# A change to a kernel

A Trainium2 kernel in raw Bass. Each change is traced through the code before it is run; then its result is given, and at the end why.

## The inputs

From the reference program:

~~~python
kernel_name = 'mk_adaln_d2_jaxref_r8_079e14'
~~~

The reference program's inputs, by name, type and shape:

~~~text
L0_attn_x: float32 [16, 512, 128]
L0_attn_A: float32 [128, 16, 16]
L0_attn_Bp: float32 [128, 16]
L0_attn_Cp: float32 [128, 16]
L0_attn_Dp: float32 [128]
L0_attn_Wg: float32 [128, 128]
L0_attn_bg: float32 [128]
L0_attn_gamma: float32 [128]
L0_attn_beta: float32 [128]
L0_ffn_gate_w: float32 [128, 8]
L0_ffn_gate_b: float32 [8]
L0_ffn_expert_w: float32 [8, 128, 128]
L0_ffn_expert_b: float32 [8, 128]
L0_c: float32 [16, 128]
L0_wmod: float32 [128, 768]
L1_attn_Wq: float32 [128, 128]
L1_attn_bq: float32 [128]
L1_attn_Wk: float32 [128, 128]
L1_attn_bk: float32 [128]
L1_attn_Wv: float32 [128, 128]
L1_attn_bv: float32 [128]
L1_attn_Wo: float32 [128, 128]
L1_attn_bo: float32 [128]
L1_ffn_norm_scale: float32 [128]
L1_ffn_gate_w: float32 [128, 8]
L1_ffn_gate_b: float32 [8]
L1_ffn_mlp1_w: float32 [8, 128, 512]
L1_ffn_mlp1_b: float32 [8, 512]
L1_ffn_mlp2_w: float32 [8, 256, 128]
L1_ffn_mlp2_b: float32 [8, 128]
L1_c: float32 [16, 128]
L1_wmod: float32 [128, 768]
~~~

## The kernel

This version passes the check below. Parts that the changes do not touch are left out, as marked.

~~~python
from contextlib import ExitStack
import concourse.bass as bass
from concourse import mybir
from concourse.alu_op_type import AluOpType as ALU
F32 = mybir.dt.float32
BF16 = mybir.dt.bfloat16
I32 = mybir.dt.int32
U32 = mybir.dt.uint32
ACT = mybir.ActivationFunctionType
AX = mybir.AxisListType
P = 128
D = 128
C = 4
N = 16
R = 8
# ... lines 16 to 18 left out
E = 8
I2 = 512
U = 4
EPS = 1e-5
# ... lines 23 to 28 left out
ROWS = ("ga_gamma", "ga_beta", "cb1", "sb1", "gb1")
def build(nc, a, out):
    B = a["x"].shape[0]
    NI = B // U
    TILES = B * C
    rows_dram = nc.dram_tensor("rows_dram", [B, len(ROWS) * D], F32).ap()
    taps_dram = nc.dram_tensor("taps_dram", [D, 2 * P], F32)
    ctx = ExitStack()
    names_used = []
    with ctx:
        def sb(name, shape, dt=F32, scope=ctx):
            names_used.append(name)
            return scope.enter_context(nc.sbuf_tensor(f"{name}_{len(names_used)}", shape, dt))
        phase_sems = []
        passed = nc.alloc_semaphore(name="passed")
        def sem(name):
            phase_sems.append(nc.alloc_semaphore(name=name))
            return phase_sems[-1]
        def hold(eng, semaphore, value, i=None):
            eng.wait_ge(semaphore, value)
            eng.sem_inc(passed, 1)
        def wait(eng, semaphore, value):
            eng.wait_ge(semaphore, value)
# ... lines 52 to 58 left out
        def k(name, parts=P):
            at, width = CON[name]
            return con[0:parts, at:at + width]
        ident = k("ident")
        def ps3(j):
            return ps[:, 3 * j:3 * j + 3, :].rearrange("p k n -> p (k n)")
        x_tok = sb("x_tok", [P, TILES, D])
# ... lines 66 to 71 stand in the diff
        toep = [sb(f"toep{u}", [P, R, P], scope=ssm) for u in range(U)]
        wg = sb("wg", [P, D], scope=ssm)
        bg = sb("bg", [P, 1], scope=ssm)
        with ExitStack() as sc:
# ... lines 76 to 125 left out
            s_rows = sem("s_rows")
# ... lines 127 to 161 left out
            with nc.Block() as block:
                @block.sync
                def _(sp):
# ... lines 165 to 171 left out
                    def load(b):
                        sp.dma_start(x_tok[:, b * C:(b + 1) * C, :], a["x"][b].rearrange("(c p) d -> p c d", p=P)).then_inc(s_x[b // U], 16)
# ... lines 174 to 178 left out
                    for j, name in enumerate(("gamma", "beta")):
                        sp.dma_start(vecs[:, j, :], a[name].partition_broadcast(B)).then_inc(s_par, 16)
# ... lines 181 to 187 left out
                    sp.wait_ge(s_rows, 1)
                    sp.dma_start(rows_dram, rowv[:, :, :].rearrange("b j d -> b (j d)")).then_inc(s_rout, 16)
# ... lines 190 to 198 left out
                def _(pool):
                    nc.gpsimd.memset(cbd[:, :, :], 0.0).then_inc(s_zero, 1)
                    nc.gpsimd.memset(dcol[:, :], 0.0).then_inc(s_zero, 1)
                    nc.gpsimd.memset(taps[:, :, 0:P], 0.0).then_inc(s_zero, 1)
                    nc.gpsimd.memset(states_of[:, :, CARRY, :], 0.0).then_inc(s_zero, 1)
                    def roots(i):
                        ts = slice(i * NT1, (i + 1) * NT1)
                        pool.wait_ge(s_mv, i + 1)
                        nc.gpsimd.tensor_scalar(rstd[:, ts], mv[:, ts, 1], EPS, None, ALU.add).then_inc(s_ve, 1)
                        pool.wait_ge(s_ve, i + 1)
                        nc.gpsimd.tensor_tensor(rstd[:, ts], rstd[:, ts], k("minus_half"), ALU.pow).then_inc(s_rs, 1)
                    pool.wait_ge(s_con, 16)
                    for i in range(NI):
                        roots(i)
                @block.vector
                def _(dve):
                    seen = [0]
                    def statistics(many):
                        for t in range(seen[0], seen[0] + many):
                            if t % NT1 == 0:
                                dve.wait_ge(s_x[t // NT1], 16 * U)
                            last = nc.vector.bn_stats(st[:, t, :], x_tok[:, t, :])
                        last.then_inc(s_st, many)
                        dve.wait_ge(s_st, seen[0] + many)
                        for t in range(seen[0], seen[0] + many):
                            last = nc.vector.bn_aggr(mv[:, t, :], st[:, t, :])
                            if t % NT1 == NT1 - 1:
                                last.then_inc(s_mv, 1)
                        seen[0] += many
# ... lines 228 to 249 left out
                    def gate_step(n):
# ... lines 251 to 271 left out
                        if n == 4:
                            nc.vector.tensor_scalar(mod_t[:, GA_BO, :], mod_t[:, GA1, :], bo[:, :], None, ALU.mult)
                            nc.vector.tensor_tensor(rowv[:, 0, :], ga0[:, :], vecs[:, 0, :], ALU.mult)
                            nc.vector.tensor_tensor(rowv[:, 1, :], ga0[:, :], vecs[:, 1, :], ALU.mult).then_inc(s_rows, 1)
# ... lines 276 to 287 left out
                    for lv in range(LEVELS):
                        m = 1 << lv
                        for q in range(FOURS):
# ... lines 291 to 303 left out
                            if slot == 17:
                                dve.wait_ge(s_zero, 1)
                                nc.vector.tensor_tensor(cbd[:, :, 0:R], ccol[:, :].unsqueeze(2).to_broadcast([P, G, R]),
                                                        k("group_of").unsqueeze(1).to_broadcast([P, G, R]), ALU.mult).then_inc(s_cbd, 1)
# ... lines 308 to 337 left out
                def _(act):
# ... lines 339 to 403 left out
                def _(pe):
# ... lines 405 to 496 left out
        with ExitStack() as sc:
# ... lines 498 to 509 left out
            s_c1 = [sem(f"p2_carry_product{j}") for j in range(2)]
            s_c2 = [sem(f"p2_carried{j}") for j in range(2)]
            s_cb = sem("p2_carry_spread")
# ... lines 513 to 518 stand in the diff
                      carried0=s_c2[0], carried1=s_c2[1], spread=s_cb, out_ps=s_y, kept=s_yc)
            class Group:
                def __init__(self, eng, i):
                    self.eng, self.i, self.made = eng, i, {}
                def value(self, per, k):
                    if isinstance(self.i, int):
                        return self.i * per + k
                    if (per, k) not in self.made:
                        self.made[per, k] = self.eng.snap(self.i * per + k)
# ... lines 528 to 530 left out
                def done(self, name, v):
                    if self.exists(v):
                        self.eng.wait_ge(s2[name], self.value(U, v + 1))
                def channels(self, v, first=0, many=R):
                    at = (self.i * U + v) * R + first
                    return xg[:, at:at + many, :] if isinstance(self.i, int) else xg[:, bass.ds(at, many), :]
            def groups(eng, body, back=0):
                for i in range(G // U):
# ... lines 539 to 546 stand in the diff
                            src = bass.AP(taps_dram, (g.i * U + v) * (R * 2 * P) + 1, [[1, P], [2 * P, R], [1, P]])
                            sp.dma_start(toep[v][:, :, :], src).then_inc(s_toep[v], 16)
                    groups(sp, body)
                    for u in range(U):
                        sp.wait_ge(s_toep[u], 16 * (G // U - 1))
                @block.scalar
                def _(act):
                    def body(g, steps):
                        for v in steps:
                            if g.exists(v - 4):
                                g.done("out_ps", v - 4)
                                nc.scalar.activation(g.channels(v - 4), ps[:, 4 + v % U, 0:R * TS].rearrange("p (r t) -> p r t", r=R), ACT.Copy).then_inc(s_yc, 1)
                    groups(act, body, back=4)
                @block.vector
                def _(dve):
# ... lines 562 to 566 left out
                    def body(g, steps):
                        for v in steps:
# ... lines 569 to 580 left out
                            if g.exists(v - 2):
# ... lines 582 to 584 left out
                                for c in range(1, C):
                                    src = by_chunk(ends[u][:, :], c - 1)
# ... lines 587 to 593 left out
                def _(pe):
# ... lines 595 to 625 left out
                                                                g.channels(v - 3, r, 1), start=False, stop=(r == R - 1))
                                last.then_inc(s_y, 1)
# ... lines 628 to 638 stand in the diff
            ebf = sb("ebf", [K3, D], scope=sc)
            ebr = sb("ebr", [K3, D], scope=sc)
            ebh = sb("ebh", [K3, D], BF16, scope=sc)
            ebx = sb("ebx", [K3, D], BF16, scope=sc)
# ... lines 643 to 649 stand in the diff
            xn = [sb(f"xn{w}", [P, C, D], scope=sc) for w in range(2)]
            f_t = [sb(f"f_t{w}", [P, C * P], scope=sc) for w in range(W)]
# ... lines 652 to 656 left out
            top = sb("top", [P, C, 8], scope=sc)
            idx = sb("idx", [P, C, 8], U32, scope=sc)
# ... lines 659 to 664 stand in the diff
            down = sb("down", [P, E], scope=sc)
            hot = sb("hot", [P, C, K3], scope=sc)
            TURN, BACK, LOGIT, HOT = 2, 3, 4, 5
            names = ("weights", "split", "y_mean", "x_mean", "mean2", "y_sum", "y_sq", "y_ve", "y_rs", "y_shift", "y_normed", "gamma", "beta", "joined",
                     "x_sum", "x_sq", "x_ve", "x_rs", "x_shift", "normed", "turned", "feat", "lg_ps", "equal", "down", "lg", "max", "idx", "idf", "hot",
                     "hot_ps", "hot_b", "masked", "product", "moe_t", "moe_ps", "added", "sum2", "sq2", "ve2", "rs2", "shift2")
            s = {nm: sem(f"moe_{nm}") for nm in names}
            s_rows = [sem(f"moe_rows{w}") for w in range(W)]
# ... lines 673 to 675 left out
            def tiles(ap, w):
                return ap[:, w * C:(w + 1) * C]
# ... lines 678 to 681 left out
            def done(eng, name, w):
                if exists(w):
                    eng.wait_ge(s[name], w + 1)
# ... lines 685 to 690 stand in the diff
                    eng.wait_ge(s[name], w * E + e + 1)
            with nc.Block() as block:
                @block.sync
                def _(sp):
# ... lines 695 to 702 stand in the diff
                        sp.dma_start(ebf[j * E:(j + 1) * E, :], a["eb0"]).then_inc(s["weights"], 16)
                    sp.dma_start(ew0[:, :, :], a["ew0"]).then_inc(s["weights"], 16)
# ... lines 705 to 711 stand in the diff
                        landed(sp, s_wide, w - W)
                        sp.dma_start(hot_dram[w % W], hot_b[w % W][0:E, :]).then_inc(s_kept[w % W], 16)
                    def spread(w):
                        expert(sp, "masked", w - W, E - 1)
                        landed(sp, s_kept, w)
                        sp.dma_start(wide[w % W][:, :, :], hot_dram[w % W].partition_broadcast(P)).then_inc(s_wide[w % W], 16)
                    load_ahead(0)
                    load_ahead(1)
                    for w in range(B):
                        load_ahead(w + 2)
# ... lines 722 to 728 stand in the diff
                    def means(w, summed, total, shift, mean):
                        if exists(w):
                            done(pool, summed, w)
                            nc.gpsimd.tensor_scalar(tiles(shift, w), tiles(total, w), 1.0 / D, None, ALU.mult).then_inc(s[mean], 1)
                    def scales(w, found, squares, rs, shift, mean, ve, made, shifted):
                        if exists(w):
                            done(pool, found, w)
                            nc.gpsimd.tensor_scalar(tiles(rs, w), tiles(squares, w), 1.0 / D ** 3, EPS, ALU.mult, ALU.add).then_inc(s[ve], 1)
                            done(pool, ve, w)
                            nc.gpsimd.tensor_tensor(tiles(rs, w), tiles(rs, w), k("minus_half")[:, 0:C], ALU.pow).then_inc(s[made], 1)
                            done(pool, made, w)
                            done(pool, mean, w)
                            nc.gpsimd.tensor_tensor(tiles(shift, w), tiles(shift, w), tiles(rs, w), ALU.mult).then_inc(s[shifted], 1)
                    def moments_mean(w):
                        done(pool, "y_sq", w)
                        nc.gpsimd.tensor_scalar(tiles(shift_y, w), moments[:, w * C:(w + 1) * C, 0], -1.0, None, ALU.mult).then_inc(s["y_mean"], 1)
                    def moments_scale(w):
                        done(pool, "y_sq", w)
                        nc.gpsimd.tensor_scalar(tiles(rs_y, w), moments[:, w * C:(w + 1) * C, 1], 1.0, EPS, ALU.mult, ALU.add).then_inc(s["y_ve"], 1)
                        done(pool, "y_ve", w)
                        nc.gpsimd.tensor_tensor(tiles(rs_y, w), tiles(rs_y, w), k("minus_half")[:, 0:C], ALU.pow).then_inc(s["y_rs"], 1)
# ... lines 750 to 755 stand in the diff
                        means(w, "x_sum", sum_x, shift_x, "x_mean")
                    def mean_2(w):
                        means(w, "sum2", sum_2, shift2, "mean2")
                    def scale_y(w):
                        scales(w, "y_sq", sq_y, rs_y, shift_y, "y_mean", "y_ve", "y_rs", "y_shift")
                    def scale_x(w):
                        scales(w, "x_sq", sq_x, rs_x, shift_x, "x_mean", "x_ve", "x_rs", "x_shift")
                    def scale_2(w):
# ... lines 764 to 773 stand in the diff
                    mean_y(10); scale_y(10); mean_2(2); scale_2(2); beta(10); mean_x(9); scale_x(9); mean_y(11); scale_y(11); mean_2(3)
                    scale_2(3); beta(11); mean_x(10); scale_x(10); mean_y(12); scale_y(12); mean_2(4); scale_2(4); beta(12); mean_x(11)
                    scale_x(11); mean_y(13); scale_y(13); mean_2(5); scale_2(5); beta(13); mean_x(12); scale_x(12); mean_y(14)
                    scale_y(14); mean_2(6); scale_2(6); beta(14); mean_x(13); scale_x(13); mean_y(15); scale_y(15); mean_2(7); scale_2(7)
                    beta(15); mean_x(14); scale_x(14); mean_2(8); scale_2(8); mean_x(15); scale_x(15); mean_2(9); scale_2(9); mean_2(10)
                    mean_2(11); mean_2(12); scale_2(10); scale_2(11); scale_2(12); mean_2(13); mean_2(14); scale_2(13); scale_2(14)
                    mean_2(15); scale_2(15)
                @block.scalar
                def _(act):
# ... lines 783 to 791 left out
                    def norm_y(w):
                        if exists(w):
                            done(act, "y_shift", w)
                            done(act, "joined", w - 2)
                            for c in range(C):
                                t = w * C + c
                                last = nc.scalar.activation(yn[w % 2][:, c, :], features_of(t), ACT.Identity, bias=shift_y[:, t:t + 1],
                                                            scale=rs_y[:, t:t + 1])
                            last.then_inc(s["y_normed"], 1)
                    def norm_x(w):
                        if exists(w):
                            done(act, "x_shift", w)
                            done(act, "turned", w - 2)
                            for c in range(C):
                                t = w * C + c
                                last = nc.scalar.activation(xn[w % 2][:, c, :], x_tok[:, t, :], ACT.Identity, bias=shift_x[:, t:t + 1],
                                                            scale=rs_x[:, t:t + 1])
                            last.then_inc(s["normed"], 1)
                    def feat(w):
                        if exists(w):
                            done(act, "turned", w)
                            expert(act, "masked", w - W, E - 1)
                            nc.scalar.activation(f_t[w % W][:, :], ps[:, TURN, :], ACT.Identity, bias=mod_t[:, SB0, w:w + 1],
                                                 scale=mod_t[:, CB0, w:w + 1]).then_inc(s["feat"], 1)
                    def hot_half(w):
                        if exists(w):
                            done(act, "hot_ps", w)
                            landed(act, s_kept, w - W)
                            nc.scalar.activation(hot_b[w % W][:, :], ps[0:K3, HOT, :], ACT.Copy).then_inc(s["hot_b"], 1)
# ... lines 821 to 825 left out
                    def squares_y(w):
                        squares(w, "y_sum", sum_y, sq_y, features_of, "y_sq", 0)
                    def squares_x(w):
# ... lines 829 to 836 stand in the diff
                    squares_x(8); scaled(3); feat(7); squares_y(10); norm_x(8); squares_2(2); norm_y(10); hot_half(6); squares_x(9)
                    scaled(4); feat(8); squares_y(11); norm_x(9); squares_2(3); norm_y(11); hot_half(7); squares_x(10); scaled(5); feat(9)
                    squares_y(12); norm_x(10); squares_2(4); norm_y(12); hot_half(8); squares_x(11); scaled(6); feat(10); squares_y(13)
                    norm_x(11); squares_2(5); norm_y(13); hot_half(9); squares_x(12); scaled(7); feat(11); squares_y(14); norm_x(12)
                    squares_2(6); norm_y(14); hot_half(10); squares_x(13); scaled(8); feat(12); squares_y(15); norm_x(13); squares_2(7)
                    norm_y(15); hot_half(11); squares_x(14); scaled(9); feat(13); norm_x(14); squares_2(8); hot_half(12); squares_x(15)
                    scaled(10); feat(14); norm_x(15); hot_half(13); squares_2(9); scaled(11); feat(15); hot_half(14); squares_2(10)
                    squares_2(11); hot_half(15); scaled(12); scaled(13); squares_2(12); scaled(14); squares_2(13); scaled(15)
                    squares_2(14); squares_2(15)
                @block.vector
                def _(dve):
                    def statistics(w):
                        for c in range(C):
                            last = nc.vector.bn_stats(halves[:, c, :], features_of(w * C + c))
                        last.then_inc(s["y_sum"], 1)
                        done(dve, "y_sum", w)
                        for c in range(C):
                            last = nc.vector.bn_aggr(moments[:, w * C + c, :], halves[:, c, :])
                        last.then_inc(s["y_sq"], 1)
                        done(dve, "y_sq", w)
                    def sum_features(w):
# ... lines 858 to 872 stand in the diff
                            done(dve, "joined", w)
                            nc.vector.tensor_reduce(tiles(sum_x, w), tiles(x_tok, w), AX.X, ALU.add, negate=True).then_inc(s["x_sum"], 1)
                    def best(w):
                        if exists(w):
                            done(dve, "lg_ps", w)
                            nc.vector.tensor_tensor(logit[:, :, :], ps[:, LOGIT, 0:C * E].rearrange("p (t e) -> p t e", e=E),
                                                    gb0[:, :, :].to_broadcast([P, C, E]), ALU.add).then_inc(s["lg"], 1)
                            done(dve, "lg", w)
                            nc.vector.tensor_reduce(largest[:, :], logit[:, :, :], AX.X, ALU.max).then_inc(s["max"], 1)
                            done(dve, "max", w)
                            nc.vector.tensor_tensor(equal[:, :, :], logit[:, :, :], largest[:, :].unsqueeze(2).to_broadcast([P, C, E]), ALU.is_equal).then_inc(s["equal"], 1)
                            done(dve, "equal", w)
                            nc.vector.tensor_tensor(equal[:, :, :], equal[:, :, :], down[:, :].unsqueeze(1).to_broadcast([P, C, E]), ALU.mult).then_inc(s["idx"], 1)
                            done(dve, "idx", w)
                            nc.vector.tensor_reduce(lowest[:, :], equal[:, :, :], AX.X, ALU.max).then_inc(s["idf"], 1)
                            done(dve, "idf", w)
                            done(dve, "hot_ps", w - 1)
                            nc.vector.tensor_tensor(hot[:, :, :].rearrange("p t (j e) -> p t j e", e=E),
                                                    down[:, :].unsqueeze(1).unsqueeze(1).to_broadcast([P, C, 3, E]),
                                                    lowest[:, :].unsqueeze(2).unsqueeze(3).to_broadcast([P, C, 3, E]), ALU.is_equal).then_inc(s["hot"], 1)
                    def added(w):
                        if exists(w):
                            done(dve, "moe_ps", w)
                            nc.vector.tensor_tensor(tiles(x_tok, w), tiles(x_tok, w), ps[:, BACK, :].rearrange("p (c d) -> p c d", c=C), ALU.add).then_inc(s["added"], 1)
                    def sum_x2(w):
                        if exists(w):
                            done(dve, "added", w)
# ... lines 900 to 907 stand in the diff
                        nc.vector.tensor_scalar(which[:, :], which[:, :], 1.0, None, ALU.min).then_inc(s["split"], 1)
                        dve.wait_ge(s["split"], 3)
                        for j in range(2):
                            nc.vector.tensor_copy(ebh[:, :], ebf[:, :]).then_inc(s["split"], 1)
                            dve.wait_ge(s["split"], 3 * j + 4)
                            nc.vector.tensor_scalar(ebr[:, :], ebh[:, :], which[:, j:j + 1], None, ALU.mult).then_inc(s["split"], 1)
                            dve.wait_ge(s["split"], 3 * j + 5)
                            nc.vector.tensor_tensor(ebf[:, :], ebf[:, :], ebr[:, :], ALU.subtract).then_inc(s["split"], 1)
                            dve.wait_ge(s["split"], 3 * j + 6)
                        nc.vector.tensor_copy(ebx[:, :], ebf[:, :]).then_inc(s["split"], 1)
                    def mask(w, e):
                        if e == 0:
# ... lines 920 to 928 stand in the diff
                    mask(2, 2); mask(2, 3); mask(2, 4); mask(2, 5); mask(2, 6); joined(7); added(1); sum_x1(7); mask(2, 7); mask(3, 0)
                    sum_features(9); mask(3, 1); gamma(8); mask(3, 2); sum_x2(1); mask(3, 3); best(5); mask(3, 4); joined(8); mask(3, 5)
                    added(2); mask(3, 6); sum_x1(8); mask(3, 7); mask(4, 0); sum_features(10); mask(4, 1); gamma(9); mask(4, 2); sum_x2(2)
                    mask(4, 3); best(6); mask(4, 4); joined(9); mask(4, 5); added(3); mask(4, 6); sum_x1(9); mask(4, 7); mask(5, 0)
                    sum_features(11); mask(5, 1); gamma(10); mask(5, 2); sum_x2(3); mask(5, 3); best(7); mask(5, 4); joined(10)
                    mask(5, 5); added(4); mask(5, 6); sum_x1(10); mask(5, 7); mask(6, 0); sum_features(12); mask(6, 1); gamma(11)
                    mask(6, 2); sum_x2(4); mask(6, 3); best(8); mask(6, 4); joined(11); mask(6, 5); added(5); mask(6, 6); sum_x1(11)
                    mask(6, 7); mask(7, 0); sum_features(13); mask(7, 1); gamma(12); mask(7, 2); sum_x2(5); mask(7, 3); best(9)
# ... lines 937 to 949 left out
                def _(pe):
# ... lines 951 to 1011 left out
                    product(13, 5); product(13, 6); turn_back(12); product(13, 7); bias(14); product(14, 0); product(14, 1)
                    product(14, 2); product(14, 3); product(14, 4); product(14, 5); product(14, 6); product(14, 7); bias(15)
# ... lines 1014 to 1019 stand in the diff
        S = 2
        SP = S * P
# ... lines 1022 to 1026 left out
        room = xg[:, :, :].rearrange("p d t -> p (d t)") if D * TILES >= E * WB + 2 * E * D else sb("room", [P, E * WB + 2 * E * D])
        w1b1 = room[:, 0:E * WB]
        V = 8
        GT = 4
# ... lines 1031 to 1052 left out
        with ExitStack() as sc:
# ... lines 1054 to 1070 left out
            W = 4
            PB = 8
            KB = 3
            rows = [sb(f"rows{u}", [P, 3, D], scope=sc) for u in range(W)]
# ... lines 1075 to 1125 left out
            s_rows = [sem(f"p3_rows{u}") for u in range(W)]
# ... lines 1127 to 1167 left out
            class Tiles:
# ... lines 1169 to 1178 left out
                def done(self, name, v, alone=False):
                    if self.exists(v):
                        (hold if alone else wait)(self.eng, m[name], self.value(V, v + 1))
                def landed(self, sems, v, per=1):
                    if self.exists(v):
                        wait(self.eng, sems[v % V], self.value(16 * per, 16 * per * (v // V) + 16 * per))
                def grouped(self, name, v, per=1, k=1, alone=False):
                    if self.exists(v):
                        (hold if alone else wait)(self.eng, m[name], self.value(per * V // GT, per * (v // GT) + k))
# ... lines 1188 to 1202 left out
            def need(eng, name, count):
                if count > seen.get((eng, name), 0):
                    eng.wait_ge(s[name], count)
# ... lines 1206 to 1218 left out
            with nc.Block() as block:
                @block.sync
                def _(sp):
                    sp.dma_start(bkf[:, :], a["bqkv"][D:QK].partition_broadcast(3)).then_inc(s["first"], 16)
                    sp.dma_start(wqkv[:, :], a["Wqkv_t"]).then_inc(s["first"], 16)
                    sp.dma_start(b2f, a["b2"].rearrange("e d -> (e d)").partition_broadcast(3)).then_inc(m["bias"], 16)
# ... lines 1225 to 1235 left out
                    sp.dma_start(gb[:, 0, :], a["gb1"].partition_broadcast(P)).then_inc(s["weights"], 16)
                    def load(w):
                        sp.dma_start(rows[w % W][:, :, :], rows_dram[w:w + 1, 2 * D:5 * D].rearrange("o (j d) -> (o j) d", d=D).partition_broadcast(P)).then_inc(
                            s_rows[w % W], 16)
# ... lines 1240 to 1246 left out
                    sp.dma_start(number[:, :], a["numbers"][0:BT].partition_broadcast(P)).then_inc(s["experts"], 16)
# ... lines 1248 to 1251 left out
                    for u in range(W):
                        sp.wait_ge(s_rows[u], 16 * (B // W))
# ... lines 1254 to 1264 left out
                    def body(t, steps):
# ... lines 1266 to 1270 left out
                        if isinstance(t.i, int) and t.i == 0:
                            sp.dma_start(gates[:, :, :], rows_dram[:, 4 * D:5 * D].partition_broadcast(P)).then_inc(s_gate, 16)
# ... lines 1273 to 1287 left out
                def _(pool):
# ... lines 1289 to 1343 left out
                def _(act):
# ... lines 1345 to 1367 left out
                    def payload(w):
                        if exists(w):
# ... lines 1370 to 1374 left out
                            nc.scalar.activation(pay[w % PB][:, :, D:D + 1], place[:, :].unsqueeze(2), ACT.Copy, bias=float(2 * C * P * w)).then_inc(s["pay"], 1)
# ... lines 1376 to 1459 left out
                    def feat(w):
                        if exists(w):
                            need(act, "turned", w + 1)
                            need(act, "k_ps", w - 1)
                            need(act, "q_ps", w - 1)
                            need(act, "v_ps", w - 1)
                            nc.scalar.activation(f_t[w % 2][:, :], ps[:, X_TURN, :], ACT.Identity, bias=mod_t[:, SA1, w:w + 1],
                                                 scale=mod_t[:, CA1, w:w + 1]).then_inc(s["feat"], 1)
# ... lines 1468 to 1563 left out
                    for b in range(B):
                        act.wait_ge(s_total, b + 1)
                        act.dma_start(out[b].rearrange("(c p) d -> p c d", p=P), x_tok[:, b * C:(b + 1) * C, :]).then_inc(s_done, 16)
                    act.wait_ge(s_done, 16 * B)
                @block.vector
                def _(dve):
# ... lines 1570 to 1586 left out
                    nc.vector.tensor_copy(bk3[0:3, :, :], bkf[:, :].unsqueeze(1).to_broadcast([3, C, D])).then_inc(s["split"], 1)
# ... lines 1588 to 1604 left out
                    nc.vector.tensor_copy(earlier[:, :], k("before"))
# ... lines 1606 to 1609 left out
                    nc.vector.tensor_scalar(slot0[:, :], k("iota"), float(CAP), None, ALU.mult).then_inc(s["init"], 1)
# ... lines 1611 to 1691 left out
                    def modulated(w):
                        if exists(w):
                            dve.wait_ge(s_rows[w % W], 16 * (w // W) + 16)
                            need(dve, "normed", w + 1)
                            nc.vector.tensor_tensor(h4[w % 2][:, :, :], h4[w % 2][:, :, :], rows[w % W][:, 0:1, :].to_broadcast([P, C, D]), ALU.mult).then_inc(s["cb"], 1)
                            need(dve, "cb", w + 1)
                            nc.vector.tensor_tensor(h4[w % 2][:, :, :], h4[w % 2][:, :, :], rows[w % W][:, 1:2, :].to_broadcast([P, C, D]), ALU.add).then_inc(s["h4"], 1)
                    def gated(w):
                        if exists(w):
                            need(dve, "h4", w + 1)
                            need(dve, "x4", w - 1)
                            nc.vector.tensor_tensor(gx[w % 2][:, :, :], h4[w % 2][:, :, :], rows[w % W][:, 2:3, :].to_broadcast([P, C, D]), ALU.mult).then_inc(s["gx"], 1)
# ... lines 1704 to 1707 left out
                    def logits(w):
                        if exists(w):
                            need(dve, "lg_back", w + 1)
                            need(dve, "idx", w)
                            nc.vector.tensor_tensor(logit[:, :, :], ps[:, LOGIT, 0:P].rearrange("p (t e) -> p t e", t=C)[:, :, 0:E],
                                                    gb[:, :, :].to_broadcast([P, C, E]), ALU.add).then_inc(s["lg"], 1)
# ... lines 1714 to 1719 left out
                    def chosen(w):
                        if exists(w):
# ... lines 1722 to 1732 left out
                            nc.vector.tensor_tensor(hot[:, :, :, :], k("iota").unsqueeze(1).unsqueeze(1).to_broadcast([P, 2, C, E]),
                                                    idf[:, :, :].unsqueeze(3).to_broadcast([P, 2, C, E]), ALU.is_equal).then_inc(s["hot"], 1)
# ... lines 1735 to 1745 left out
                    def ranked(w):
                        if exists(w):
                            need(dve, "rank_ps", w + 1)
                            need(dve, "sel", w)
                            nc.vector.tensor_tensor(rank[:, :, :], ps[:, RANK, 0:C * E].rearrange("p (e t) -> p t e", e=E),
                                                    slot0[:, :].unsqueeze(1).to_broadcast([P, C, E]), ALU.add).then_inc(s["rank"], 1)
                    def placed(w):
                        if exists(w):
                            need(dve, "rank", w + 1)
                            need(dve, "pos", w)
                            nc.vector.tensor_tensor(sel[:, :, :, :], hot[:, :, :, :], rank[:, :, :].unsqueeze(1).to_broadcast([P, 2, C, E]), ALU.mult).then_inc(s["sel"], 1)
# ... lines 1757 to 1768 left out
                    def numbers():
# ... lines 1770 to 1772 left out
                        nc.vector.tensor_scalar(beside[:, :, 0], number[:, :], float(SP), float(2 * TILES * P), ALU.mult, ALU.add).then_inc(s["beside"], 1)
# ... lines 1774 to 1844 left out
                    def weights_and_places(t, v):
                        gs_, tiles = slice(v, v + GT), t.at(v, GT)
# ... lines 1847 to 1859 left out
                        nc.vector.tensor_tensor(own[:, 1, gs_, :], own[:, 1, gs_, :], surplus[:, tiles].unsqueeze(2).to_broadcast([P, GT, S]), ALU.max).then_inc(m["own"], 1)
                        t.grouped("own", v, 4, 3)
                        nc.vector.tensor_tensor(own[:, 1, gs_, :], own[:, 1, gs_, :], beside[:, tiles, :], ALU.min).then_inc(m["own"], 1)
# ... lines 1863 to 1892 left out
                    def scaled(b):
                        dve.wait_ge(s_sum, b + 1)
                        nc.vector.tensor_tensor(part[b % Q][:, :, 1, :], part[b % Q][:, :, 0, :], gates[:, b:b + 1, :].to_broadcast([P, C, D]), ALU.mult).then_inc(s_scaled, 1)
                    def total(b):
                        dve.wait_ge(s_scaled, b + 1)
                        xs = x_tok[:, b * C:(b + 1) * C, :]
                        nc.vector.tensor_tensor(xs, xs, part[b % Q][:, :, 1, :], ALU.add).then_inc(s_total, 1)
# ... lines 1900 to 1905 left out
                def _(pe):
# ... lines 1907 to 2203 left out
def constants():
    import numpy as np
    q = np.arange(P)
    parts = dict(
        ident=np.eye(P),
        upto=q[:, None] <= q[None],
        before=q[:, None] < q[None],
# ... lines 2211 to 2213 left out
        iota=np.broadcast_to(np.arange(E), (P, E)),
# ... lines 2215 to 2217 left out
        minus_half=np.full((P, 16), -0.5))
    return np.concatenate([parts[name] for name in CON], 1).astype(np.float32)
def layouts(i):
# ... lines 2221 to 2225 left out
    tiles = i["L0_attn_x"].shape[0] * C
    return dict(
# ... lines 2228 to 2233 left out
        gamma=i["L0_attn_gamma"], beta=i["L0_attn_beta"], bo=i["L1_attn_bo"][:, None],
# ... lines 2235 to 2256 left out
~~~

## The check

Each version is built for the chip and then run in the instruction-level simulator with its race detector on. The run must end, and the outputs must be finite and agree with the reference within bounds. A version can fail by a data race, a semaphore race, a deadlock, NaN or inf, wrong values, a read of memory that it has not written, or a refusal by the build. The simulator fills memory that was never written with NaN and refuses most reads of bytes that still belong to an earlier tile. The race detector takes semaphore waits and drains, with what follows from them, as order. Queue order serves between TensorE's matmuls and transposes, except in the row-tile case below; on another engine it does not order a compute instruction's write after an earlier compute instruction's read, whatever the distance. It also counts as data races, when nothing orders them, two engines on one PSUM bank and 32-partition quadrant, reads included; two matmuls from different row tiles of one tiling mode into one bank and quadrant; and two Pool instructions in which different Q7 cores both read or both write the same 16 partitions, the cores being counted from each operand's start partition. A wait on an engine's compute instruction covers its earlier compute instructions. Most reads of SBUF or PSUM bytes last written under another tensor's name are refused, padding included.

## Change 1, to the kernel above

~~~diff
--- before.py
+++ after.py
@@ -66,6 +66,11 @@
         xg = sb("xg", [P, D, TILES])
         mod_t = sb("mod_t", [P, 9, B])
         SA0, CA0, SB0, CB0, GB0, SA1, CA1, GA1, GA_BO = range(9)
+        W = 4
+        rs2 = sb("rs2", [P, TILES])
+        shift2 = sb("shift2", [P, TILES])
+        front = ExitStack()
+        rows = [sb(f"rows{w}", [P, 2, D], scope=front) for w in range(W)]
         ssm = ExitStack()
         states_of = sb("states_of", [P, G, 3, P], scope=ssm)
         TO_STATE, CARRY, TO_OUT = range(3)
@@ -513,6 +518,8 @@
             s_y = sem("p2_outputs")
             s_yc = sem("p2_outputs_kept")
             s_z = sem("p2_cleared")
+            s_ahead = sem("p2_rows_ahead")
+            s_offset = sem("p2_offsets_added")
             def by_chunk(ap, c):
                 return ap.rearrange("p (b c) -> p b c", c=C)[:, :, c]
             s2 = dict(ends_ps=s_e, masked=s_em, ends=s_er, carry_ps0=s_c1[0], carry_ps1=s_c1[1],
@@ -539,8 +546,18 @@
                     body(Group(eng, i), range(U))
                 body(Group(eng, G // U), range(back))
             with nc.Block() as block:
+                @block.gpsimd
+                def _(pool):
+                    pool.wait_ge(s_ahead, W * 16)
+                    for w in range(W):
+                        xs = x_tok[:, w * C:(w + 1) * C, :]
+                        nc.gpsimd.tensor_tensor(xs, xs, rows[w][:, 1:2, :].to_broadcast([P, C, D]), ALU.add).then_inc(s_offset, 1)
+                    pool.wait_ge(s_offset, W)
                 @block.sync
                 def _(sp):
+                    for w in range(W):
+                        src = rows_dram[w:w + 1, 0:2 * D]
+                        sp.dma_start(rows[w][:, :, :], src.rearrange("o (j d) -> (o j) d", d=D).partition_broadcast(P)).then_inc(s_ahead, 16)
                     def body(g, steps):
                         for v in steps if g.i else ():
                             g.done("out_ps", v - U)
@@ -628,11 +645,8 @@
                     groups(pe, body, back=3)
         ssm.close()
         end_phase()
-        rs2 = sb("rs2", [P, TILES])
-        shift2 = sb("shift2", [P, TILES])
         NT = U * C
         with ExitStack() as sc:
-            W = 4
             K3 = 3 * E
             hot_dram = nc.dram_tensor("hot_dram", [W, E, C * P], BF16).ap()
             ew0 = sb("ew0", [P, E, D], scope=sc)
@@ -643,7 +657,6 @@
             which = sb("which", [K3, 2], scope=sc)
             gw0 = sb("gw0", [P, E], scope=sc)
             gb0 = sb("gb0", [P, 1, E], scope=sc)
-            rows = [sb(f"rows{w}", [P, 2, D], scope=sc) for w in range(W)]
             sum_y, sq_y, rs_y, shift_y, sum_x, sq_x, rs_x, shift_x, sum_2, sq_2 = (sb(f"stat{j}", [P, TILES], scope=sc) for j in range(10))
             junk = [sb(f"junk{j}", [P, C, D], scope=sc) for j in range(3)]
             yn = [sb(f"yn{w}", [P, C, D], scope=sc) for w in range(2)]
@@ -659,6 +672,7 @@
             idf = sb("idf", [P, C, 1], scope=sc)
             halves = sb("halves", [P, C, 6], scope=sc)
             moments = sb("moments", [P, 6 * C, 2], scope=sc)
+            moments_x = sb("moments_x", [P, 2 * C, 2], scope=sc)
             equal = sb("equal", [P, C, E], scope=sc)
             largest = sb("largest", [P, C], scope=sc)
             lowest = sb("lowest", [P, C], scope=sc)
@@ -685,6 +699,12 @@
             def landed(eng, sems, w):
                 if exists(w):
                     eng.wait_ge(sems[w % W], 16 * (w // W) + 16)
+            def rows_landed(eng, w):
+                if W <= w < B:
+                    eng.wait_ge(s_rows[w % W], 16 * (w // W))
+            def offset(eng, w):
+                if W <= w < B:
+                    eng.wait_ge(s["beta"], w + 1 - W)
             def expert(eng, name, w, e):
                 w, e = w + e // E, e % E
                 if exists(w):
@@ -695,8 +715,6 @@
                     def load(w):
                         src = rows_dram[w:w + 1, 0:2 * D]
                         sp.dma_start(rows[w % W][:, :, :], src.rearrange("o (j d) -> (o j) d", d=D).partition_broadcast(P)).then_inc(s_rows[w % W], 16)
-                    for w in range(W):
-                        load(w)
                     sp.dma_start(gw0[:, :], a["gw0"]).then_inc(s["weights"], 16)
                     sp.dma_start(gb0[:, 0, :], a["gb0"].partition_broadcast(P)).then_inc(s["weights"], 16)
                     for j in range(3):
@@ -705,7 +723,7 @@
                     def load_ahead(w):
                         if exists(w + W):
                             done(sp, "gamma", w)
-                            done(sp, "beta", w)
+                            offset(sp, w)
                             load(w + W)
                     def kept(w):
                         done(sp, "hot_b", w)
@@ -722,7 +740,7 @@
                         kept(w)
                         spread(w)
                     for w in range(W):
-                        landed(sp, s_rows, B - W + w)
+                        rows_landed(sp, B - W + w)
                         landed(sp, s_wide, B - W + w)
                 @block.gpsimd
                 def _(pool):
@@ -750,6 +768,17 @@
                         done(pool, "y_rs", w)
                         done(pool, "y_mean", w)
                         nc.gpsimd.tensor_tensor(tiles(shift_y, w), tiles(shift_y, w), tiles(rs_y, w), ALU.mult).then_inc(s["y_shift"], 1)
+                    def x_mean(w):
+                        done(pool, "x_sq", w)
+                        nc.gpsimd.tensor_scalar(tiles(shift_x, w), moments_x[:, w * C:(w + 1) * C, 0], -1.0, None, ALU.mult).then_inc(s["x_mean"], 1)
+                    def x_scale(w):
+                        done(pool, "x_sq", w)
+                        nc.gpsimd.tensor_scalar(tiles(rs_x, w), moments_x[:, w * C:(w + 1) * C, 1], 1.0, EPS, ALU.mult, ALU.add).then_inc(s["x_ve"], 1)
+                        done(pool, "x_ve", w)
+                        nc.gpsimd.tensor_tensor(tiles(rs_x, w), tiles(rs_x, w), k("minus_half")[:, 0:C], ALU.pow).then_inc(s["x_rs"], 1)
+                        done(pool, "x_rs", w)
+                        done(pool, "x_mean", w)
+                        nc.gpsimd.tensor_tensor(tiles(shift_x, w), tiles(shift_x, w), tiles(rs_x, w), ALU.mult).then_inc(s["x_shift"], 1)
                     def mean_y(w):
                         means(w, "y_sum", sum_y, shift_y, "y_mean")
                     def mean_x(w):
@@ -764,10 +793,11 @@
                         scales(w, "sq2", sq_2, rs2, shift2, "mean2", "ve2", "rs2", "shift2")
                     def beta(w):
                         if exists(w):
-                            landed(pool, s_rows, w)
+                            rows_landed(pool, w)
                             nc.gpsimd.tensor_tensor(tiles(x_tok, w), tiles(x_tok, w), rows[w % W][:, 1:2, :].to_broadcast([P, C, D]), ALU.add).then_inc(s["beta"], 1)
-                    moments_mean(0); moments_scale(0); moments_mean(1); moments_scale(1); moments_mean(2); beta(0); moments_scale(2); moments_mean(3); beta(1); moments_scale(3)
-                    mean_x(0); mean_x(1); scale_x(0); scale_x(1); beta(2); beta(3); beta(4); moments_mean(4); moments_mean(5); moments_scale(4); moments_scale(5)
+                    moments_mean(0); moments_scale(0); moments_mean(1); moments_scale(1); moments_mean(2); moments_scale(2)
+                    x_mean(0); x_scale(0); x_mean(1); x_scale(1); moments_mean(3); moments_scale(3); moments_mean(4); moments_scale(4); beta(4)
+                    moments_mean(5); moments_scale(5)
                     beta(5); beta(6); mean_x(2); mean_y(6); mean_y(7); mean_y(8); scale_y(6); scale_x(2); mean_x(3); mean_x(4); scale_x(3)
                     scale_x(4); scale_y(7); beta(7); mean_x(5); mean_x(6); scale_y(8); scale_x(5); scale_x(6); mean_2(0); scale_2(0)
                     beta(8); mean_x(7); scale_x(7); mean_y(9); scale_y(9); mean_2(1); scale_2(1); beta(9); mean_x(8); scale_x(8)
@@ -829,8 +859,8 @@
                         squares(w, "x_sum", sum_x, sq_x, lambda t: x_tok[:, t, :], "x_sq", 2)
                     def squares_2(w):
                         squares(w, "sum2", sum_2, sq_2, lambda t: x_tok[:, t, :], "sq2", 1)
-                    norm_y(0); norm_y(1); norm_y(2); squares_x(0); squares_x(1); norm_y(3); norm_x(0); norm_x(1); feat(0); squares_y(6)
-                    squares_y(7); feat(1); hot_half(0); norm_y(4); norm_y(5); hot_half(1); squares_x(2); squares_x(3); squares_x(4)
+                    norm_y(0); norm_y(1); norm_x(0); feat(0); norm_x(1); norm_y(2); feat(1); hot_half(0); norm_y(3); squares_y(6)
+                    hot_half(1); squares_y(7); norm_y(4); norm_y(5); squares_x(2); squares_x(3); squares_x(4)
                     norm_x(2); norm_y(6); feat(2); norm_x(3); norm_x(4); scaled(0); feat(3); hot_half(2); norm_y(7); squares_y(8); feat(4)
                     squares_x(5); hot_half(3); squares_x(6); scaled(1); norm_x(5); squares_2(0); norm_x(6); feat(5); norm_y(8)
                     hot_half(4); squares_x(7); scaled(2); feat(6); squares_y(9); norm_x(7); squares_2(1); norm_y(9); hot_half(5)
@@ -858,15 +888,25 @@
                         if exists(w):
                             nc.vector.tensor_reduce(tiles(sum_y, w), xg[:, :, w * C:(w + 1) * C].rearrange("p d c -> p c d"), AX.X, ALU.add,
                                                     negate=True).then_inc(s["y_sum"], 1)
+                    def statistics_x(w):
+                        done(dve, "joined", w)
+                        for c in range(C):
+                            last = nc.vector.bn_stats(halves[:, c, :], x_tok[:, w * C + c, :])
+                        last.then_inc(s["x_sum"], 1)
+                        done(dve, "x_sum", w)
+                        for c in range(C):
+                            last = nc.vector.bn_aggr(moments_x[:, w * C + c, :], halves[:, c, :])
+                        last.then_inc(s["x_sq"], 1)
+                        done(dve, "x_sq", w)
                     def gamma(w):
                         if exists(w):
                             done(dve, "y_normed", w)
-                            landed(dve, s_rows, w)
+                            rows_landed(dve, w)
                             nc.vector.tensor_tensor(yn[w % 2][:, :, :], yn[w % 2][:, :, :], rows[w % W][:, 0:1, :].to_broadcast([P, C, D]), ALU.mult).then_inc(s["gamma"], 1)
                     def joined(w):
                         if exists(w):
                             done(dve, "gamma", w)
-                            done(dve, "beta", w)
+                            offset(dve, w)
                             nc.vector.tensor_tensor(tiles(x_tok, w), tiles(x_tok, w), yn[w % 2][:, :, :], ALU.add).then_inc(s["joined"], 1)
                     def sum_x1(w):
                         if exists(w):
@@ -900,8 +940,6 @@
                             nc.vector.tensor_reduce(tiles(sum_2, w), tiles(x_tok, w), AX.X, ALU.add, negate=True).then_inc(s["sum2"], 1)
                     def bias_pieces():
                         dve.wait_ge(s["weights"], 6 * 16)
-                        nc.vector.tensor_scalar(down[:, :], k("iota"), -1.0, float(E), ALU.mult, ALU.add).then_inc(s["down"], 1)
-                        dve.wait_ge(s["down"], 1)
                         for j in range(2):
                             nc.vector.tensor_scalar(which[:, j:j + 1], k("token", K3)[:, 0:1], float(1 - E * (j + 1)), 0.0, ALU.add, ALU.max).then_inc(s["split"], 1)
                         dve.wait_ge(s["split"], 2)
@@ -920,9 +958,11 @@
                             landed(dve, s_wide, w)
                         expert(dve, "product", w, e - 4)
                         nc.vector.tensor_tensor(masked[e % 4][:, :], f_t[w % W][:, :], wide[w % W][:, e, :], ALU.mult).then_inc(s["masked"], 1)
-                    statistics(0); statistics(1); statistics(2); statistics(3); gamma(0); joined(0); gamma(1); sum_x1(0)
-                    joined(1); sum_x1(1); statistics(4); statistics(5); gamma(2); sum_features(6); bias_pieces(); sum_features(7)
-                    best(0); gamma(3); joined(2); joined(3); sum_x1(2); sum_x1(3); best(1); sum_features(8); gamma(4); gamma(5); joined(4)
+                    nc.vector.tensor_scalar(down[:, :], k("iota"), -1.0, float(E), ALU.mult, ALU.add).then_inc(s["down"], 1)
+                    dve.wait_ge(s["down"], 1)
+                    statistics(0); statistics(1); statistics(2); gamma(0); joined(0); statistics_x(0); gamma(1); joined(1); statistics_x(1)
+                    statistics(3); statistics(4); best(0); bias_pieces(); gamma(2); joined(2); sum_x1(2); statistics(5); best(1); gamma(3)
+                    joined(3); sum_x1(3); sum_features(6); sum_features(7); sum_features(8); gamma(4); gamma(5); joined(4)
                     joined(5); sum_x1(4); sum_x1(5); mask(0, 0); mask(0, 1); mask(0, 2); mask(0, 3); mask(0, 4); mask(0, 5); mask(0, 6)
                     mask(0, 7); mask(1, 0); mask(1, 1); mask(1, 2); gamma(6); best(2); mask(1, 3); joined(6); sum_x1(6); mask(1, 4)
                     best(3); gamma(7); mask(1, 5); mask(1, 6); added(0); mask(1, 7); sum_x2(0); best(4); mask(2, 0); mask(2, 1)
@@ -1014,6 +1054,7 @@
                     turn_back(13); product(15, 0); product(15, 1); product(15, 2); product(15, 3); turn_back(14); product(15, 4)
                     product(15, 5); product(15, 6); product(15, 7); turn_back(15)
         end_phase()
+        front.close()
         QK = 2 * D
         VE = HD + 1
         PAY = D + 4
~~~

### Trace

1. The hunks in order.
 - Names: `W = 4`, `rs2` and `shift2` (64 fp32 each) and `rows[0..3]` (`[P, 2, D]`, stack `front`) are now allocated before `ssm`.
 - Phase 2 gains semaphores `s_ahead` and `s_offset`, four SP row loads, and a Pool block adding beta rows into `x_tok` tiles 0 to 15.
 - Phase 3 drops its own allocations, adds `moments_x` (`[P, 2C, 2]`), `rows_landed` and `offset`, and drops the first four loads.
 - Pool gains `x_mean`/`x_scale` and loses `beta(0..3)`. DVE gains `statistics_x` for w = 0, 1. `down` moves to the front. The ACT, Pool and DVE opening orders change.
 - `front.close()` comes after that phase.

2. Allocation order. `rs2` and `shift2` enter `ctx` before `front`. Then come `front`, `ssm` and the phase stacks. `ssm.close()` runs before phase 3's `sc` opens, and `front.close()` runs after `sc` has ended, so release is last in, first out. Phases 1 and 2 grow by 4 × 1024 + 512 = 4608 bytes per partition. The phase 1 and 2 totals cannot be formed. The printed large pieces are `x_tok` 32768, `xg` 32768, `states_of` 24576 and `toep` 16384, together 106496, against about 208 KiB usable. Hidden lines could rebind `W`, but no printed line between does.

3. Phase 2 loads. Four DMAs each add 16 to `s_ahead`, and Pool waits `W * 16` = 64. They share a semaphore, so an intermediate count would say nothing, as the Trainium skill's DMA page warns. Here the wait is for the full total, which only completion of all four reaches. Is `rows_dram` complete? Its write adds 16 to `s_rout` in phase 1. The matching wait is not printed, so no fault can rest there.

4. Phase 2 Pool adds. Both inputs and the output lie in SBUF and start at partition 0, with the same shape as the old `beta`, so each Q7 core keeps its own 16 partitions. The four instructions touch different `x_tok` tiles. Does anything else in phase 2 use `x_tok`? The printed code works on `xg`, `ps`, `toep` and `ends`. `pool.wait_ge(s_offset, W)` completes the writes before the block ends. The same wait completes the reads of `rows`, so phase 3's `load(4)` into `rows[0]` cannot overtake them.

5. Row counts in phase 3. `load(4)` is the first increment of `s_rows[0]`, giving 16. `rows_landed(…, 4)` waits 16 × (4 // 4) = 16. For w = 8 it waits 32, after two loads; for w = 12..15 it waits 48, after three. For w < 4 nothing waits, and the rows landed in phase 2. Before each reload SP waits for `gamma` w, and for w ≥ 4 also `beta` ≥ w − 3. Pool's first `beta` is `beta(4)`, making 1, and later calls run in order to `beta(15)`, making 12. `joined(4)` waits 1 and `joined(15)` waits 12, both exact.

6. The removed `beta` waits for w = 0..3. `joined(0)` adds `yn[0]` to an `x_tok` tile finished in phase 2. SP `load_ahead(0)` needs only `gamma(0)`, the remaining reader of `rows[0]`.

7. `statistics_x`. It reads `x_tok` after `joined` w. `halves` is shared with `statistics`, but each routine ends with a wait on its own aggregate, so the next write of `halves` follows the previous read. `moments_x` is indexed 0..3 and 4..7 in 8 slots. `x_mean` gives −mean; `x_scale` gives (var + EPS)^−0.5 and then the product. These match the bias and scale used by `norm_x`.

8. Could `x_sq` be met by different engines? DVE makes 1 and 2; ACT makes 3 onward in `squares_x(2)`. The body of `squares` is hidden, but it takes `"x_sum"` and `sum_x`. That third `x_sum` comes from `sum_x1(2)`, after DVE's own `done(dve, "x_sq", 1)`. So ACT's increment follows value 2. The `y_sq` handover has the same order: `statistics(5)` ends before `sum_features(6)` supplies `y_sum` 7.

9. Opening deadlock trace.
 - DVE runs `statistics` 0..2; Pool makes `y_shift` 1..3; ACT runs `norm_y(0)` and `norm_y(1)`.
 - DVE `gamma(0)`, `joined(0)`, `statistics_x(0)` feed Pool `x_scale(0)`, then ACT `norm_x(0)`.
 - `feat(0)` needs PE's turn of tile 0. `gamma(1)`, `joined(1)` and `statistics_x(1)` need only `norm_y(1)`, so `norm_x(1)` is reachable.
 - `norm_y(2)` needs `y_shift` 3 and `joined` 1; both exist.
 - `best(0)` needs `lg_ps` 1, fed by `feat(0)`. Even if PE turns tile 1 first, `norm_x(1)` precedes any need of `best(0)`.
 - `bias_pieces` needs weights 96: six DMAs. `gamma(2)` needs `norm_y(2)`, which may sit behind only `norm_x(1)`. `best(1)` needs `feat(1)`, ahead of `hot_half(0)`.
 - `norm_y(3)` needs Pool `moments_scale(3)`, fed by `statistics(3)` before `best(0)`.

10. Next stretch. ACT `squares_y(6)` needs `sum_features(6)`, which stands after `gamma(3)`; that needs only `norm_y(3)`, already earlier on ACT. `statistics(5)` precedes it and feeds `moments_scale(5)`. ACT `norm_y(4)` and `norm_y(5)` need `joined` 3 and 4. DVE `gamma(4)`, `gamma(5)`, `sum_x1(4)` then release `squares_x(4)`. Pool `mean_y(8)` needs `sum_features(8)`, placed before `gamma(4)`. `beta(6)` needs `load(6)`, after `gamma(2)`. `beta(7)` needs `load(7)` in SP's loop trip 1, after `hot_b` 1 and `gamma(3)`; both are reached.

11. PE's order is left out. ACT now puts `norm_y(4)` and `norm_y(5)` after `hot_half(1)`. If PE asks for `product(0, 0)` before the second hot turn, a cycle arises: the first mask needs `gamma(5)`, which needs `norm_y(5)`. The old order allowed such a PE sequence. No printed line shows it, so this stays a residual risk. `turn(2)` cannot precede the second hot turn, because old ACT already had `hot_half(1)` before `norm_x(2)`.

12. `down`. It is written first and waited for, and only then does `best(0)` read it. Moving it out of `bias_pieces` supports the earlier `best(0)`. `which` and `split` keep their counts 3, 6, 9.

13. Tail. SP's last loop waits `s_rows` for 12..15 at 48, so every load is collected before `front.close()`. Semaphore counts of `x_mean`, `x_ve`, `x_rs` and `x_shift` stay one per w in ascending order.

14. Weighing. No certain fault appears. The riskiest new access is the Pool addition into `x_tok` in phase 2, closed by the full wait on `s_ahead` and the closing wait on `s_offset`. The remaining danger is the hidden PE order in step 11. The forecast is that the version passes.

Verdict before the run: it passes the check (chance of passing: 82 in 100).

### Result

The version passed the check. It also gave the right result on a Trainium2 chip.

## Why change 1 passed

A near version read memory that it had not written, or went out of bounds:

~~~text
RuntimeError: Attempt to read data for sbuf tensor down_119 (id: 124) accessed memory that's potentially conflicting with
  - wmod_30 (line 41, 
~~~

From that version to this one:

~~~diff
--- before.py
+++ after.py
@@ -941,6 +941,4 @@
                     def bias_pieces():
                         dve.wait_ge(s["weights"], 6 * 16)
-                        nc.vector.tensor_scalar(down[:, :], k("iota"), -1.0, float(E), ALU.mult, ALU.add).then_inc(s["down"], 1)
-                        dve.wait_ge(s["down"], 1)
                         for j in range(2):
                             nc.vector.tensor_scalar(which[:, j:j + 1], k("token", K3)[:, 0:1], float(1 - E * (j + 1)), 0.0, ALU.add, ALU.max).then_inc(s["split"], 1)
@@ -961,4 +959,6 @@
                         expert(dve, "product", w, e - 4)
                         nc.vector.tensor_tensor(masked[e % 4][:, :], f_t[w % W][:, :], wide[w % W][:, e, :], ALU.mult).then_inc(s["masked"], 1)
+                    nc.vector.tensor_scalar(down[:, :], k("iota"), -1.0, float(E), ALU.mult, ALU.add).then_inc(s["down"], 1)
+                    dve.wait_ge(s["down"], 1)
                     statistics(0); statistics(1); statistics(2); gamma(0); joined(0); statistics_x(0); gamma(1); joined(1); statistics_x(1)
                     statistics(3); statistics(4); best(0); bias_pieces(); gamma(2); joined(2); sum_x1(2); statistics(5); best(1); gamma(3)
~~~

The change brings `best(0)` forward: it now runs before `bias_pieces()` in the DVE sequence. `best` reads `down` twice, first in the `ALU.mult` into `equal`, then in the `ALU.is_equal` that builds `hot`. The place most easily broken is therefore the first write of `down`. It is kept right by `nc.vector.tensor_scalar(down[:, :], k("iota"), -1.0, float(E), ALU.mult, ALU.add)` and `dve.wait_ge(s["down"], 1)`, now placed ahead of `statistics(0)`.

In the near version that pair still stood inside `bias_pieces`, so `best(0)` read `down` before anything had written it in this phase. Its bytes were last written under an earlier tensor's name, and the message says so: a read of `down_119` conflicts with `wmod_30`. The two differing hunks move only those two lines.

In the kernel before the change, the old order protected the read: `bias_pieces(); sum_features(7)` preceded `best(0)`. The deciding rule, that most reads of SBUF or PSUM bytes last written under another tensor's name are refused, comes from the check and its message. On a chip the same order would feed leftover bytes into the one-hot choice; that was not run.

The trace in hindsight. The forecast was right. Step 12 holds the deciding fact: `down` is written and waited for before `best(0)`. Step 14 instead names the Pool addition into `x_tok` as the riskiest access.

Step 9 holds where it says `norm_y(2)` "may sit behind only `norm_x(1)`". ACT also issues `feat(0)` before it, but DVE reaches `gamma(2)` only after `best(0)`, whose `lg_ps` the step has fed by `feat(0)`.

Steps 3, 8 and 11 meet left-out lines: the `s_rout` wait, the body of `squares`, and the PE order. The pass settles for the simulator that step 11's cycle does not arise, that the space suffices, and that no race was found over `rows_dram`. The correct chip result agrees, without proving those orders.

To carry over. When a call is moved ahead of another in raw Bass, list every buffer it reads and check that the first write of each, such as a constant built inside a helper that used to run earlier, still comes first with its wait.
